# A change to a kernel

A Trainium2 kernel in Tile for eight cores. Each change is traced through the code before it is run; then its result is given, and at the end why.

## The inputs

From the reference program:

~~~python
kernel_name = 'mk_prb_d1_jaxref_r8_709e4a'
_drawn_inputs = setup_float32
def setup_float32(seed: int=0):
    np.random.seed(seed)
    _w = jnp.asarray
    def _L0_attn_setup():
        import jax, jax.numpy as jnp
        import numpy as np
        B, S, D = (4, 256, 256)
        H, HD = (16, 128)
        key = jax.random.key(0)
        ks = jax.random.split(key, 5)
        sd = 1.0 / np.sqrt(D)
        return {'hidden_states': jax.random.normal(ks[0], (B, S, D), dtype=jnp.float32), 'Wq': jax.random.uniform(ks[1], (D, H * HD), jnp.float32, -sd, sd), 'Wk': jax.random.uniform(ks[2], (D, H * HD), jnp.float32, -sd, sd), 'Wv': jax.random.uniform(ks[3], (D, H * HD), jnp.float32, -sd, sd), 'Wo': jax.random.uniform(ks[4], (H * HD, D), jnp.float32, -sd, sd)}
    _L0_attn_in = _L0_attn_setup()
    def _L0_ffn_setup():
        import jax, jax.numpy as jnp
        import numpy as np
        HID = 256
        INTER = 1024
        NEXP = 8
        TOPK = 2
        EPS = 1e-05
        def _mock_fused_moe(x, selected_experts, routing_weights, expert_weight):
            y = jnp.einsum('bsh,hd->bsd', x, expert_weight)
            scale = routing_weights.sum(axis=-1, keepdims=True)
            return y * scale
        key = jax.random.key(0)
        ks = jax.random.split(key, 6)
        s = lambda fan_in: 1.0 / np.sqrt(fan_in)
        return {'hidden_states': jax.random.normal(ks[0], (4, 512, HID), dtype=jnp.float32), 'gate_w': jax.random.uniform(ks[1], (HID, NEXP), jnp.float32, -s(HID), s(HID)), 'up_w': jax.random.uniform(ks[2], (HID, INTER), jnp.float32, -s(HID), s(HID)), 'down_w': jax.random.uniform(ks[3], (INTER, HID), jnp.float32, -s(INTER), s(INTER)), 'expert_weight': jax.random.normal(ks[4], (HID, HID), dtype=jnp.float32), 'ln_gamma': jnp.ones((HID,), jnp.float32), 'ln_beta': jnp.zeros((HID,), jnp.float32)}
    _L0_ffn_in = _L0_ffn_setup()
    _d = {'L0_attn_hidden_states': _L0_attn_in['hidden_states'], 'L0_attn_Wq': _L0_attn_in['Wq'], 'L0_attn_Wk': _L0_attn_in['Wk'], 'L0_attn_Wv': _L0_attn_in['Wv'], 'L0_attn_Wo': _L0_attn_in['Wo'], 'L0_ffn_gate_w': _L0_ffn_in['gate_w'], 'L0_ffn_up_w': _L0_ffn_in['up_w'], 'L0_ffn_down_w': _L0_ffn_in['down_w'], 'L0_ffn_expert_weight': _L0_ffn_in['expert_weight'], 'L0_ffn_ln_gamma': _L0_ffn_in['ln_gamma'], 'L0_ffn_ln_beta': _L0_ffn_in['ln_beta']}
    _x0 = _d['L0_attn_hidden_states']
    _d['L0_attn_hidden_states'] = jax.random.normal(jax.random.fold_in(jax.random.key(0), 1), (4, 1024, 256), dtype=_x0.dtype)
    del _x0
    return _d
def setup_float32(seed=0):
    import zlib
    import numpy as np
    out = dict(_drawn_inputs(seed))
    spreads = {'L0_ffn_ln_gamma': (1.0, 0.2), 'L0_ffn_ln_beta': (0.0, 0.1)}
    factors = {}
    for name, (base, spread) in spreads.items():
        noise = np.random.default_rng([zlib.crc32(name.encode()), seed]).standard_normal(out[name].shape)
        drawn = base * np.exp(spread * noise) if base else spread * noise
        out[name] = jnp.asarray(drawn.astype(out[name].dtype))
    for name, factor in factors.items():
        out[name] = (out[name] * factor).astype(out[name].dtype)
    return out
def setup_inputs():
    return {k: jnp.asarray(v).astype(jnp.bfloat16) for k, v in setup_float32(0).items()}
~~~

## The kernel

This version passes the check below.

~~~python
from contextlib import ExitStack
import concourse.bass as bass
from concourse import mybir
from concourse.libnrt import (
    PhysicalAddress,
    get_dma_mask_from_physical,
    logical_to_physical_core_id,
)
BF = mybir.dt.bfloat16
F32 = mybir.dt.float32
ACTF = mybir.ActivationFunctionType
ALU = mybir.AluOpType
POOL = mybir.EngineType.Pool
PE = mybir.EngineType.PE
S = 1024
NT = 8
D = 256
NH = 8
HD = 128
CH = 512
SCALE = HD ** -0.5
EPS = 1e-5
ALL = [list(range(8))]
def input_shard_spec():
    return {
        "L0_attn_hidden_states": (("core_a", "core_b"), None, None),
        "L0_attn_Wq": (None, "hbm"),
        "L0_attn_Wk": (None, "hbm"),
        "L0_attn_Wv": (None, "hbm"),
        "L0_attn_Wo": ("hbm", None),
    }
def rank0_phys(arm):
    lg, node = arm.logical, arm.node_id_4
    return logical_to_physical_core_id(lg % 128 - lg % 8, node & 1, trn_type="TRN2")
def send_to_rank0(tc, cc, sem, slot_ap, part):
    for arm in tc.SwitchCoreId([POOL]):
        target = rank0_phys(arm)
        pa = PhysicalAddress.from_phys(target)
        cc.remote_dma(
            slot_ap(arm.logical % 8), part, remote_sem=sem, pid=pa.pnc,
            routing_id=arm.pa.rid, dma_engine_mask=get_dma_mask_from_physical(arm.pa.phys, target),
        )
def wait_on_rank0(tc, cc, sem, recv):
    for arm in tc.SwitchCoreId([POOL]):
        if arm.logical % 8 == 0:
            target = rank0_phys(arm)
            total = 0
            for r in range(8):
                src = logical_to_physical_core_id(arm.logical % 128 + r, arm.node_id_4 & 1, trn_type="TRN2")
                total += bin(get_dma_mask_from_physical(src, target)).count("1")
            cc.wait_inc(sem, total, acquire=[recv])
def kernel(tc, ins, outs):
    nc = tc.nc
    x = ins["L0_attn_hidden_states"]
    out = outs[0]
    wq, wk, wv, wo = (ins["L0_attn_W" + c] for c in "qkvo")
    with ExitStack() as es:
        const = es.enter_context(tc.sbuf_pool(name="const", bufs=1))
        work = es.enter_context(tc.sbuf_pool(name="work", bufs=3))
        ps = es.enter_context(tc.psum_pool(name="ps", bufs=1))
        nc.scalar.preload_act_table_set("natural_log_exp_and_others")
        xt = const.tile([128, NT, D], BF, name="xt")
        def load_x(t):
            nc.sync.dma_start(out=xt[:, t:t + 2, :], in_=x[0, t * 128:(t + 2) * 128, :].rearrange("(t p) d -> p t d", p=128))
        def weight(eng, name, w, parts=1):
            t = const.tile([128, w.shape[0] // 128, w.shape[1]], BF, name=name)
            n = w.shape[1] // parts
            for i in range(parts):
                eng.dma_start(out=t[:, :, i * n:(i + 1) * n], in_=w[:, i * n:(i + 1) * n].rearrange("(k p) n -> p k n", p=128))
            return t
        load_x(0)
        load_x(2)
        wv_s = weight(nc.scalar, "wv_s", wv, 2)
        wq_s = weight(nc.sync, "wq_s", wq)
        wk_s = weight(nc.scalar, "wk_s", wk)
        load_x(4)
        load_x(6)
        pid = nc.partition_id()
        half = pid % 2
        epst = const.tile([128, 1], F32, name="epst")
        nc.vector.memset(epst[:], EPS)
        warm = const.tile([128, 512], BF, name="warm")
        nc.vector.memset(warm[:], 0.0)
        ident = const.tile([128, 128], BF, name="ident")
        nc.gpsimd.memset(ident[:], 1.0)
        nc.gpsimd.affine_select(out=ident[:], in_=ident[:], pattern=[[1, 128]], compare_op=ALU.is_equal, fill=0.0, base=0, channel_multiplier=-1)
        vaug = const.tile([128, NT, NH, 130], BF, name="vaug")
        nc.gpsimd.memset(vaug[:, :, :, 128:130], 1.0)
        resf = const.tile([128, NT, 256], BF, name="resf")
        nc.gpsimd.memset(resf[:].bitcast(F32), 0.0)
        recv0 = const.tile([128, 8, 4, 256], BF, name="recv0")
        recv1 = const.tile([128, 4, 8, 256], BF, name="recv1")
        nc.gpsimd.memset(recv0[:].bitcast(F32), 0.0)
        nc.gpsimd.memset(recv1[:].bitcast(F32), 0.0)
        cc = es.enter_context(tc.collective(replica_groups=ALL, shared_outs=[recv0[:], recv1[:]], sems=5))
        xnT = const.tile([128, 2, S], BF, name="xnT")
        xfT = const.tile([128, 2, 512], BF, name="xfT")
        qT = const.tile([128, NH, S], BF, name="qT")
        kT = const.tile([128, NH, S], BF, name="kT")
        oT = const.tile([128, NH, S], BF, name="oT")
        hT = const.tile([128, 8, 512], BF, name="hT")
        part = const.tile([128, NT, 256], BF, name="part")
        def bank(tag, dt=F32, cols=512):
            bufs = {"sp": 3, "op": 2, "pj": 2}[tag]
            return ps.tile([128, cols], dt, name=tag, tag=tag, bufs=bufs)
        tpb = ps.tile([128, 4, 256], BF, name="tpb")
        tpn = [0]
        def tslot():
            tpn[0] += 1
            return tpb[:, tpn[0] % 4, :]
        es.enter_context(tc.manual_schedule(engines={PE, POOL}))
        w_ps = bank("sp")
        for _ in range(6):
            nc.tensor.matmul(w_ps[:], lhsT=warm[:, 0:128], rhs=warm[:], start=True, stop=True)
        def rstd_of(var_ap, n, tag):
            r = work.tile([128, n], F32, name=tag)
            nc.scalar.activation(out=r[:], in_=var_ap, func=ACTF.Ln, bias=epst[:])
            nc.scalar.activation(out=r[:], in_=r[:], func=ACTF.Exp, scale=-0.5)
            return r
        def layernorm(t0, n):
            mv = work.tile([128, n, 2], F32, name=f"mv{n}")
            for i in range(n):
                st = work.tile([128, 6], F32, name="st")
                nc.vector.bn_stats(out=st[:], in_=xt[:, t0 + i, :])
                nc.vector.bn_aggr(out=mv[:, i, :], in_=st[:])
            r = rstd_of(mv[:, :, 1], n, f"rs{n}")
            xns = []
            for i in range(n):
                xn = work.tile([128, D], BF, name="xn", bufs=8)
                nc.vector.tensor_scalar(out=xn[:], in0=xt[:, t0 + i, :], scalar1=mv[:, i, 0:1], scalar2=r[:, i:i + 1], op0=ALU.subtract, op1=ALU.mult)
                xns.append(xn)
            return xns
        def ln_tr(t, xn):
            pt = tslot()
            for k in range(2):
                nc.tensor.transpose(pt[:, k * 128:(k + 1) * 128], xn[:, k * 128:(k + 1) * 128], ident[:])
            nc.vector.tensor_copy(out=xnT[:, :, t * 128:(t + 1) * 128], in_=pt.rearrange("p (k q) -> p k q", k=2))
        def proj_qk(w_s, dst, h, c, eng):
            p = bank("pj")
            for k in range(2):
                nc.tensor.matmul(p[:], lhsT=w_s[:, k, h * 128:(h + 1) * 128], rhs=xnT[:, k, c * CH:(c + 1) * CH], start=k == 0, stop=k == 1)
            eng(out=dst[:, h, c * CH:(c + 1) * CH], in_=p[:])
        def proj_v(t, g, eng=None):
            p = bank("pj")
            for k in range(2):
                nc.tensor.matmul(p[:], lhsT=xnT[:, k, t * 128:(t + 1) * 128], rhs=wv_s[:, k, g * 512:(g + 1) * 512], start=k == 0, stop=k == 1)
            (eng or nc.scalar.copy)(out=vaug[:, t, g * 4:(g + 1) * 4, 0:128], in_=p[:].rearrange("p (h d) -> p h d", h=4))
        def score_groups(c):
            d = 4 * c
            return [[(j, 0)] for j in range(d)] + [[(d, 0)], [(d + 1, 1), (d + 3, 3)], [(d + 2, 2)]]
        def scores(h, c, g, blocks):
            sp = bank("sp")
            pt = work.tile([128, CH], BF, name="pt", tag="pt", bufs=16)
            o = 0
            for (j, q0) in g:
                w = CH - q0 * 128
                nc.tensor.matmul(sp[:, o:o + w], lhsT=kT[:, h, j * 128:(j + 1) * 128], rhs=qT[:, h, c * CH + q0 * 128:(c + 1) * CH], start=True, stop=True)
                for q in range(q0, 4):
                    blocks[j, q] = pt[:, o + (q - q0) * 128:o + (q - q0 + 1) * 128]
                o += w
            nc.scalar.activation(out=pt[:, 0:o], in_=sp[:, 0:o], func=ACTF.Exp, scale=SCALE)
            for (j, q0) in g:
                if j >= 4 * c:
                    b = blocks[j, q0]
                    nc.gpsimd.affine_select(out=b, in_=b, pattern=[[1, 128]], compare_op=ALU.is_ge, fill=0.0, base=0, channel_multiplier=-1)
        opt = {}
        def pv(h, c, q, blocks):
            if q % 2 == 0:
                opt[h, c] = bank("op")
            op = opt[h, c][:].rearrange("p (i n) -> p i n", i=2)
            for j in range(4 * c + q + 1):
                nc.tensor.matmul(op[:, q % 2, 0:129], lhsT=blocks[j, q], rhs=vaug[:, j, h, 0:129], start=j == 0, stop=j == 4 * c + q)
            if q % 2 == 0:
                return
            rl = work.tile([128, 2], F32, name="rl")
            nc.vector.reciprocal(out=rl[:], in_=op[:, :, 128])
            ob = work.tile([128, 2, 128], BF, name="ob", bufs=4)
            nc.vector.tensor_tensor(out=ob[:], in0=op[:, :, 0:128], in1=rl[:].unsqueeze(2).broadcast_to([128, 2, 128]), op=ALU.mult)
            def tr():
                tp = tslot()
                for i in range(2):
                    nc.tensor.transpose(tp[:, i * 128:(i + 1) * 128], ob[:, i, :], ident[:])
                q0 = (4 * c + q - 1) * 128
                nc.vector.tensor_copy(out=oT[:, h, q0:q0 + 256], in_=tp)
            late.append([2, tr])
        def ffn_in(c):
            nc.vector.tensor_copy(out=xfT[:, :, c * 256:(c + 1) * 256], in_=xnT[:, :, bass.ds(c * 512 + half * 256, 256)])
        def ffn_up(c, m0):
            cs = slice(c * 256, (c + 1) * 256)
            p = bank("pj")
            for i in range(2):
                m = m0 + i
                for k in range(2):
                    nc.tensor.matmul(p[:, i * 256:(i + 1) * 256], lhsT=up_s[:, k, m * 128:(m + 1) * 128], rhs=xfT[:, k, cs], start=k == 0, stop=k == 1)
            r = work.tile([128, 512], BF, name="relu")
            nc.scalar.activation(out=r[:], in_=p[:], func=ACTF.Relu)
            r3 = r[:].rearrange("p (i n) -> p i n", i=2)
            nc.vector.tensor_tensor(out=hT[:, m0:m0 + 2, cs], in0=r3, in1=r3, op=ALU.mult)
        moes = {}
        def ffn_moe(t):
            p = bank("pj")
            for k in range(2):
                nc.tensor.matmul(p[:, 0:264], lhsT=xfT[:, k, t * 128:(t + 1) * 128], rhs=eg_s[:, k, :], start=k == 0, stop=k == 1)
            top = work.tile([128, 8], F32, name="top")
            nc.vector.max(out=top[:], in_=p[:, 256:264])
            sc = work.tile([128, 1], F32, name="sc")
            nc.vector.tensor_tensor(out=sc[:], in0=top[:, 0:1], in1=top[:, 1:2], op=ALU.add)
            moes[t] = work.tile([128, 256], F32, name="moe", bufs=4)
            nc.scalar.activation(out=moes[t][:], in_=p[:, 0:256], func=ACTF.Copy, scale=sc[:])
        def ffn_down(t):
            p = bank("pj")
            for m in range(8):
                nc.tensor.matmul(p[:, 0:256], lhsT=hT[:, m, t * 128:(t + 1) * 128], rhs=dn_s[:, m, :], start=m == 0, stop=m == 7)
            y = work.tile([128, 256], F32, name="y")
            nc.vector.tensor_tensor(out=y[:], in0=p[:, 0:256], in1=moes[t][:], op=ALU.add)
            st = work.tile([128, 6], F32, name="st2")
            mv = work.tile([128, 2], F32, name="mv2")
            nc.vector.bn_stats(out=st[:], in_=y[:])
            nc.vector.bn_aggr(out=mv[:], in_=st[:])
            r = rstd_of(mv[:, 1:2], 1, "rs1")
            nc.vector.tensor_scalar(out=y[:], in0=y[:], scalar1=mv[:, 0:1], scalar2=r[:], op0=ALU.subtract, op1=ALU.mult)
            nc.gpsimd.tensor_tensor(out=y[:], in0=y[:], in1=gam[:], op=ALU.mult)
            nc.gpsimd.tensor_tensor(out=y[:], in0=y[:], in1=bet[:], op=ALU.add)
            nc.vector.tensor_tensor(out=resf[:, bass.ds((t // 2) * 4 + half * 2 + t % 2, 1), :], in0=y[:].unsqueeze(1), in1=xf[:, t:t + 1, :], op=ALU.add)
        wop = {}
        def wo_tile(t, hs, tag="pj"):
            if 0 in hs:
                wop[t] = bank(tag)
            for h in hs:
                nc.tensor.matmul(wop[t][:, 0:256], lhsT=oT[:, h, t * 128:(t + 1) * 128], rhs=wo_s[:, h, :], start=h == 0, stop=h == NH - 1)
            if NH - 1 in hs:
                nc.vector.tensor_tensor(out=part[:, t, :], in0=wop[t][:, 0:256], in1=resf[:, t, :], op=ALU.add)
        def out_tiles(t0, n, eng):
            for t in range(t0, t0 + n):
                o = work.tile([128, 4, 256], BF, name="fin", bufs=4)
                r = recv0[:, :, t, :] if t < 4 else recv1[:, t - 4, :, :]
                r = r.rearrange("p (b s) d -> p b s d", s=2)
                eng.tensor_tensor(out=o[:], in0=r[:, :, 0, :], in1=r[:, :, 1, :], op=ALU.add)
                nc.sync.dma_start(out=out[:, t * 128:(t + 1) * 128, :].rearrange("b p d -> p b d"), in_=o[:])
        late = []
        def run(atom):
            atom()
            for e in late:
                e[0] -= 1
            while late and late[0][0] < 0:
                late.pop(0)[1]()
        def flush():
            while late:
                late.pop(0)[1]()
        def mix(ss, os):
            done = 0
            for i, s in enumerate(ss):
                run(s)
                upto = (i + 1) * len(os) // len(ss)
                for o in os[done:upto]:
                    run(o)
                done = upto
        vcopy, acopy = nc.vector.tensor_copy, nc.scalar.copy
        P = lambda f, *a: (lambda: f(*a))
        xn = layernorm(0, 2)
        ln_tr(0, xn[0])
        ln_tr(1, xn[1])
        xn += layernorm(2, 2)
        proj_v(0, 0)
        proj_v(0, 1)
        ln_tr(2, xn[2])
        proj_v(1, 0)
        proj_v(1, 1)
        ln_tr(3, xn[3])
        eg_s = const.tile([128, 2, 264], BF, name="eg_s")
        nc.sync.dma_start(out=eg_s[:, :, 0:256], in_=ins["L0_ffn_expert_weight"][:, :].rearrange("(k p) n -> p k n", p=128))
        nc.sync.dma_start(out=eg_s[:, :, 256:264], in_=ins["L0_ffn_gate_w"][:, :].rearrange("(k p) n -> p k n", p=128))
        up_s = weight(nc.sync, "up_s", ins["L0_ffn_up_w"])
        dn_s = weight(nc.sync, "dn_s", ins["L0_ffn_down_w"])
        gam = const.tile([128, 256], BF, name="gam")
        bet = const.tile([128, 256], BF, name="bet")
        nc.sync.dma_start(out=gam[:], in_=ins["L0_ffn_ln_gamma"][:].partition_broadcast(128))
        nc.sync.dma_start(out=bet[:], in_=ins["L0_ffn_ln_beta"][:].partition_broadcast(128))
        wo_s = weight(nc.sync, "wo_s", wo)
        xf = const.tile([128, 4, D], BF, name="xf")
        for c in range(2):
            nc.sync.dma_start(
                out=xf[:, 2 * c:2 * c + 2, :],
                in_=x[0, bass.ds(c * 512 + half * 256, 256), :].rearrange("(t p) d -> p t d", p=128),
            )
        proj_v(2, 0)
        proj_v(2, 1)
        proj_qk(wq_s, qT, 0, 0, vcopy)
        proj_qk(wk_s, kT, 0, 0, acopy)
        xn += layernorm(4, 4)
        proj_v(3, 0)
        proj_v(3, 1)
        prev = None
        fill = [P(ln_tr, 4, xn[4]), P(ln_tr, 5, xn[5]), P(ln_tr, 6, xn[6]), P(ln_tr, 7, xn[7])]
        ffn_in(0)
        f2 = [P(ffn_up, 0, 0), P(ffn_up, 0, 2), P(ffn_up, 0, 4), P(ffn_up, 0, 6), P(ffn_moe, 0), P(ffn_moe, 1), P(ffn_down, 0), P(ffn_down, 1)]
        f3 = [P(proj_v, t, g) for t in range(4, 8) for g in range(2)]
        fill += [a for ab in zip(f3, f2) for a in ab]
        per = -(-len(fill) // NH)
        for h in range(NH):
            blocks = {}
            ss = [P(scores, h, 0, g, blocks) for g in score_groups(0)]
            nh, ncn = (h + 1, 0) if h + 1 < NH else (0, 1)
            os = [P(proj_qk, wq_s, qT, nh, ncn, vcopy), P(proj_qk, wk_s, kT, nh, ncn, acopy)]
            os += fill[h * per:(h + 1) * per]
            if prev is not None:
                os += [P(pv, h - 1, 0, q, prev) for q in range(4)]
            mix(ss, os)
            prev = blocks
        ffn_in(1)
        fills = {
            2: [P(wo_tile, t, range(NH)) for t in range(0, 2)],
            3: [P(wo_tile, t, range(NH)) for t in range(2, 4)] + [lambda: send_to_rank0(tc, cc, cc.sems[0], lambda r: recv0[:, r, :, :], part[:, 0:4, :])],
            4: [P(ffn_up, 1, 0), P(ffn_up, 1, 2)],
            5: [P(ffn_up, 1, 4), P(ffn_up, 1, 6)],
            6: [P(ffn_moe, 2), P(ffn_moe, 3), P(ffn_down, 2), P(ffn_down, 3)],
            7: [lambda: wait_on_rank0(tc, cc, cc.sems[0], recv0[:]), lambda: out_tiles(0, 4, nc.gpsimd)],
        }
        pc = (NH - 1, 0)
        for h in range(NH):
            blocks = {}
            ss = [P(scores, h, 1, g, blocks) for g in score_groups(1)]
            os = []
            if h + 1 < NH:
                os += [P(proj_qk, wq_s, qT, h + 1, 1, vcopy), P(proj_qk, wk_s, kT, h + 1, 1, vcopy)]
            os += fills.get(h, [])
            os += [P(pv, pc[0], pc[1], q, prev) for q in range(4)]
            mix(ss, os)
            prev, pc = blocks, (h, 1)
        L = range(NH - 1)
        run(P(wo_tile, 4, L, "pj"))
        pv(NH - 1, 1, 0, prev)
        pv(NH - 1, 1, 1, prev)
        run(P(wo_tile, 5, L, "pj"))
        pv(NH - 1, 1, 2, prev)
        pv(NH - 1, 1, 3, prev)
        run(P(wo_tile, 6, L, "sp"))
        run(P(wo_tile, 7, L, "sp"))
        flush()
        for t in range(4, 8):
            wo_tile(t, [NH - 1])
        for t in range(4, 8):
            send_to_rank0(tc, cc, cc.sems[t - 3], lambda r: recv1[:, t - 4, r, :], part[:, t, :])
        for t in range(4, 8):
            wait_on_rank0(tc, cc, cc.sems[t - 3], recv1[:, t - 4, :, :])
            out_tiles(t, 1, nc.vector)
~~~

## The check

Each version is built for the chip and then run in the instruction-level simulator with its race detector on. The run must end, and the outputs must be finite and agree with the reference within bounds. A version can fail by a data race, a semaphore race, a deadlock, NaN or inf, wrong values, a read of memory that it has not written, or a refusal by the build. The simulator fills memory that was never written with NaN and refuses most reads of bytes that still belong to an earlier tile. Tile gives a tile its slot at its first write; tiles of one tag take their slots in the order in which the code first writes them, while other ready work may be reordered; a deadlock over slots is found when the kernel is built.

## Change 1, to the kernel above

~~~diff
--- before.py
+++ after.py
@@ -12,6 +12,7 @@
 ALU = mybir.AluOpType
 POOL = mybir.EngineType.Pool
 PE = mybir.EngineType.PE
+DVE = mybir.EngineType.DVE
 S = 1024
 NT = 8
 D = 256
@@ -68,13 +69,11 @@
             for i in range(parts):
                 eng.dma_start(out=t[:, :, i * n:(i + 1) * n], in_=w[:, i * n:(i + 1) * n].rearrange("(k p) n -> p k n", p=128))
             return t
-        load_x(0)
-        load_x(2)
+        for t in range(0, NT, 2):
+            load_x(t)
         wv_s = weight(nc.scalar, "wv_s", wv, 2)
         wq_s = weight(nc.sync, "wq_s", wq)
         wk_s = weight(nc.scalar, "wk_s", wk)
-        load_x(4)
-        load_x(6)
         pid = nc.partition_id()
         half = pid % 2
         epst = const.tile([128, 1], F32, name="epst")
@@ -108,7 +107,8 @@
         def tslot():
             tpn[0] += 1
             return tpb[:, tpn[0] % 4, :]
-        es.enter_context(tc.manual_schedule(engines={PE, POOL}))
+        prelude = tc.manual_schedule(engines={PE, POOL, DVE})
+        prelude.__enter__()
         w_ps = bank("sp")
         for _ in range(6):
             nc.tensor.matmul(w_ps[:], lhsT=warm[:, 0:128], rhs=warm[:], start=True, stop=True)
@@ -182,7 +182,7 @@
                     nc.tensor.transpose(tp[:, i * 128:(i + 1) * 128], ob[:, i, :], ident[:])
                 q0 = (4 * c + q - 1) * 128
                 nc.vector.tensor_copy(out=oT[:, h, q0:q0 + 256], in_=tp)
-            late.append([2, tr])
+            late.append([3, tr])
         def ffn_in(c):
             nc.vector.tensor_copy(out=xfT[:, :, c * 256:(c + 1) * 256], in_=xnT[:, :, bass.ds(c * 512 + half * 256, 256)])
         def ffn_up(c, m0):
@@ -257,7 +257,8 @@
                 done = upto
         vcopy, acopy = nc.vector.tensor_copy, nc.scalar.copy
         P = lambda f, *a: (lambda: f(*a))
-        xn = layernorm(0, 2)
+        xn = layernorm(0, 1)
+        xn += layernorm(1, 1)
         ln_tr(0, xn[0])
         ln_tr(1, xn[1])
         xn += layernorm(2, 2)
@@ -287,9 +288,12 @@
         proj_v(2, 1)
         proj_qk(wq_s, qT, 0, 0, vcopy)
         proj_qk(wk_s, kT, 0, 0, acopy)
-        xn += layernorm(4, 4)
+        xn += layernorm(4, 2)
         proj_v(3, 0)
         proj_v(3, 1)
+        xn += layernorm(6, 2)
+        prelude.__exit__(None, None, None)
+        es.enter_context(tc.manual_schedule(engines={PE, POOL}))
         prev = None
         fill = [P(ln_tr, 4, xn[4]), P(ln_tr, 5, xn[5]), P(ln_tr, 6, xn[6]), P(ln_tr, 7, xn[7])]
         ffn_in(0)
@@ -314,7 +318,7 @@
             4: [P(ffn_up, 1, 0), P(ffn_up, 1, 2)],
             5: [P(ffn_up, 1, 4), P(ffn_up, 1, 6)],
             6: [P(ffn_moe, 2), P(ffn_moe, 3), P(ffn_down, 2), P(ffn_down, 3)],
-            7: [lambda: wait_on_rank0(tc, cc, cc.sems[0], recv0[:]), lambda: out_tiles(0, 4, nc.gpsimd)],
+            7: [lambda: wait_on_rank0(tc, cc, cc.sems[0], recv0[:]), lambda: out_tiles(0, 4, nc.vector)],
         }
         pc = (NH - 1, 0)
         for h in range(NH):
~~~

### Trace

1. Hunks, in the diff's order.
 - `DVE` is a new name for the Vector engine type.
 - The `load_x` calls become a loop over t = 0, 2, 4, 6; same four regions of `xt`, issued earlier on the sync queue.
 - `tc.manual_schedule(engines={PE, POOL, DVE})` is entered by hand as `prelude`.
 - `late.append([2, tr])` becomes `[3, tr]`: this moves the transpose of `ob` and the write of `oT`.
 - `layernorm(0, 2)` becomes two calls with n = 1 (tags `mv1`, `rs1`).
 - `layernorm(4, 4)` becomes `layernorm(4, 2)` and `layernorm(6, 2)` (tags `mv2`, `rs2`); the prelude is then closed and the old PE and POOL schedule is entered.
 - `out_tiles(0, 4, nc.gpsimd)` becomes `nc.vector`.

2. Loads. `range(0, NT, 2)` gives 0, 2, 4, 6, and each writes `xt[:, t:t + 2, :]`, so all 8 tiles are still written before any `bn_stats`. `wq_s` only follows later on the same queue. This is a timing change.

3. Can the DVE order of the prelude form a cycle with the PE order? In program order DVE does layernorm 0, layernorm 1, the copy of `ln_tr(0)`, the copy of `ln_tr(1)`, layernorm 2 and 3, the copies for 2 and 3, the `vcopy` of `proj_qk` into `qT`, then layernorm 4-5 and 6-7. PE does transposes 0 and 1, `proj_v(0, …)`, transpose 2, and so on. Each DVE copy needs a PE result written earlier in the code, and each PE step needs an earlier DVE result. Every edge points backwards in one program order, so no cycle exists. The "pj" tag has 2 slots; its prelude readers are scalar copies and one DVE copy, each following its matmul. `proj_v(3, …)` lies between the two layernorms and waits on neither.

4. Tags of layernorm. `mv1` is [128, 1, 2] and `rs1` [128, 1]; `rstd_of(mv[:, 1:2], 1, "rs1")` in `ffn_down` uses the same `rs1` shape. `mv2` is shared by [128, 2, 2] from `layernorm(·, 2)` and [128, 2] from `ffn_down`, and slots take the larger size. `work` has 3 buffers, and each user is read to its end by `tensor_scalar` in its own call. `xn` has `bufs=8` and exactly 8 are made: 1 + 1 + 2 + 2 + 2. The list indices `xn[0]` to `xn[7]` keep their order, and `xn[4..7]` exist before `fill` names them.

5. `out_tiles(0, 4, nc.vector)`. The operands are bf16 SBUF tiles `recv0` and `fin`, legal on VectorE, and the tail already passes `nc.vector`. On rank 0 the wait carries `acquire=[recv]` with `recv0[:]`, which precedes the reads. The other cores' sends of `part[:, 0:4, :]` come from the h = 3 fills and depend on nothing rank 0 receives, so a DVE stall there ends.

6. The `late` counter. `run` calls the atom, then subtracts 1 from every entry, then fires entries below 0. An entry of 3 made inside an atom reads 2 after that atom, then 1, 0, -1: it fires after three further `run` atoms. With 2 it fired after two. Calls of `pv` made directly do not count. Two questions arise: does `ob` run out of slots, and does some `wo_tile` read `oT` before its `tr` is issued?

7. Slots of `ob` (`bufs=4`). One tile is made per odd q. Inside `mix` at c = 0, four pv atoms are interleaved with other atoms, so at most two entries are pending. In the tail, head 6 q = 3, head 7 q = 1 and head 7 q = 3 give at most three. Four slots suffice.

8. Readers of `oT` for c = 0. Head 7's c = 0 pv atoms run in the h = 0 trip of the second loop, as `pc = (NH - 1, 0)`. Its last entry fires within three atoms, in the h = 1 trip at latest. `wo_tile(0)` is in the h = 2 fills and `wo_tile(2)` in the h = 3 fills. Both are far behind.

9. The h = 7 trip of c = 1. `score_groups(1)` has 4 + 3 = 7 groups. `os` holds 2 fills and 4 pv atoms of head 6, 6 in all. `upto` is (i+1)*6//7 = 0, 1, 2, 3, 4, 5, 6. The order is s0, s1, wait, s2, out_tiles, s3, pv0, s4, pv1, s5, pv2, s6, pv3.
 - pv1's entry reads 2 after pv1, 1 after s5, 0 after pv2, -1 after s6: fired. It writes `oT[:, 6, 512:768]`, tiles 4 and 5.
 - pv3's entry, for q0 = (4 + 3 - 1)*128 = 768, writes `oT[:, 6, 768:1024]`, tiles 6 and 7. It reads 2 when the trip ends.

10. The tail, with L = 0..6.
 - `run(P(wo_tile, 4, L, "pj"))` reads tile 4 of heads 0 to 6, all written. The pv3 entry goes to 1.
 - Two direct `pv` calls of head 7 add an entry of 3.
 - `run(P(wo_tile, 5, L, "pj"))` reads tile 5, written. The pv3 entry goes to 0; the test is `late[0][0] < 0`, so it does not fire.
 - Two more direct `pv` calls add another entry.
 - `run(P(wo_tile, 6, L, "sp"))` calls the atom first. At h = 6 its `lhsT` is `oT[:, 6, 768:896]`. The `tr` that writes it has not been called. Only after this atom does the entry reach -1 and fire.

11. With the old 2 the entry was 1, then 0 after `wo_tile(4)`, then -1 after `wo_tile(5)`: it fired just before `wo_tile(6)`. The margin was exactly zero atoms.

12. Could other code have written these bytes? `oT` is a `const` tile with no memset. Its only writer is `tr`, with disjoint ranges per head and q pair; c = 0 covers columns 0 to 511 only. So columns 768 to 895 of head 6 have no writer before this matmul. Dependencies follow code order, so the later write is held behind the read rather than ahead of it, and PE, kept in code order, issues the matmul first. The bytes are still the NaN fill, on every core.

13. Remainder of the tail. `wo_tile(7)` follows the firing and reads `oT[:, 6, 896:1024]` written. `flush()` fires head 7's entries before `wo_tile(t, [NH - 1])`. Only tile 6 is affected; its NaN would go through `wop[6]` into `part[:, 6, :]`.

14. Weighing. The schedule, the tags and the move to VectorE hold. The count of 3 leaves `wo_tile(6)` reading head 6 before its transpose exists, certain on every schedule. The first thing met is a read of memory never written; NaN in `part` and the output is its consequence. Forecast: a failure by reading unwritten memory.

Verdict before the run: it reads memory that it has not written, or goes out of bounds (chance of passing: 3 in 100).

### Result

The version read memory that it had not written, or went out of bounds.

~~~text
concourse.bass_interp.WorkerFailure: Worker process crashed during simulation: 5 (exit code 1), 7 (exit code 1), 8 (exit code 1)
Worker 5 raised RuntimeError: Attempt to read data for sbuf tensor oT_145 (id: 21) accessed memory that's uninitialized
(The other workers' errors are in this exception's `raised`, and on stderr.)
~~~

## Trying a fix

Step 10 found this fault: the uninitialized `oT_145` reported by worker 5 matches tile 6 of head 6, read before its `tr`. The repair must call that one `tr` before `wo_tile(6)`; doing so in the tail keeps the count of 3 elsewhere.

~~~diff
--- before.py
+++ after.py
@@ -339,4 +339,5 @@
         pv(NH - 1, 1, 2, prev)
         pv(NH - 1, 1, 3, prev)
+        late.pop(0)[1]()
         run(P(wo_tile, 6, L, "sp"))
         run(P(wo_tile, 7, L, "sp"))
~~~

At the patched line `late` holds head 6 q = 3, then head 7 q = 1 and q = 3, so the pop writes columns 768 to 1023 of head 6 before tiles 6 and 7 are read. Head 7's entries stay for `flush()`, which precedes their readers. Three live `ob` tiles fit in four slots. The remaining risk is a fault hidden so far in the VectorE output adds or the prelude order; neither shows one in the code, so a pass is expected. Chance of passing: 92 in 100.

The patched version passed the check.

The run confirms that the early transpose removes the unwritten read and that the rest of the change passes with it; the patched version was not run on a chip. The patch cures the fault: the write of `oT` now stands before its reader in the code. It gives up one atom of the longer deferral, for head 6's last entry only, since the pop goes round the counter. No run tested the other hunks alone.

## Why change 1 failed

The deciding rule comes from the code of `run`: it decrements only after its atom, so an entry that reaches -1 through an atom is too late for that atom's reads, and direct `pv` calls count nothing. Before the change, the count of 2 protected these lines. On a chip (not run) the matmul would take whatever bytes SBUF holds there into `part[:, 6, :]`, and a semaphore would only order the later write behind the read.

The trace in hindsight. The forecast before the run was right and reached the real cause. Steps 9 to 12 decided it, and they hold. The result settles that the read meets unwritten bytes. The patched version keeps the DVE prelude, the split layernorms, the count of 3 and `nc.vector` for the output tiles, so its pass supports steps 2 to 5, for the simulator and for these hunks together only. No step rested on a left-out line.

To carry over. When a deferral count in a run-and-decrement queue is raised, replay the countdown through the whole queue and its tail, where direct calls do not decrement, and check that each deferred write is issued before the first atom or direct call that reads its bytes.
